# A change to a kernel

A Trainium2 kernel in Tile for eight cores. Each change is traced through the code before it is run; then its result is given, and at the end why.

## The reference

~~~python
import numpy as np
import jax
import jax.numpy as jnp
def _softmax(x, axis=-1):
    return jax.nn.softmax(x, axis=axis)
def _gelu(x):
    return jax.nn.gelu(x, approximate=True)
def _silu(x):
    return jax.nn.silu(x)
def _sigmoid(x):
    return jax.nn.sigmoid(x)
def _layernorm(x, axis=-1, eps=1e-5):
    m = jnp.mean(x, axis=axis, keepdims=True)
    v = jnp.var(x, axis=axis, keepdims=True)
    return (x - m) / jnp.sqrt(v + eps)
def _scatter_add(tgt, idx, src, axis=0):
    return tgt.at[idx].add(src)
def _segment_sum(src, seg, n):
    return jax.ops.segment_sum(src, seg, n)
kernel_name = 'mk_conv_seq_d1_conv_nhwc96_fe286c'
def setup_float32(seed: int = 0):
    np.random.seed(seed)
    _w = jnp.asarray
    def _rec_inputs():
        import jax
        import jax.numpy as jnp
        _gk = jax.random.key(0)
        x = -9.26e-05 + 0.9999 * jax.random.normal(jax.random.fold_in(_gk, 1), (8, 512, 96, 96), jnp.float32)
        return x
    x = _rec_inputs()
    def _L0_conv_setup():
        import jax, jax.numpy as jnp
        import numpy as np
        B, C, H, W = (8, 512, 96, 96)
        CQ = C // 8
        NEG = jnp.float32(1e+30)
        ks = jax.random.split(jax.random.key(0), 8)
        s = 0.05
        return {'x': jax.random.normal(ks[0], (B, C, H, W), jnp.float32), 'Wq': jax.random.normal(ks[1], (CQ, C), jnp.float32) * s, 'bq': jnp.zeros((CQ,), jnp.float32), 'Wk': jax.random.normal(ks[2], (CQ, C), jnp.float32) * s, 'bk': jnp.zeros((CQ,), jnp.float32), 'Wv': jax.random.normal(ks[3], (C, C), jnp.float32) * s, 'bv': jnp.zeros((C,), jnp.float32), 'gamma': jnp.full((1,), 0.1, jnp.float32)}
    _L0_conv_all = _L0_conv_setup()
    _L0_conv_in = {k: v for k, v in _L0_conv_all.items() if k in ('Wq', 'bq', 'Wk', 'bk', 'Wv', 'bv', 'gamma', )}
    del _L0_conv_all
    return {
        "x": x,
        "L0_conv_Wq": _L0_conv_in["Wq"],
        "L0_conv_bq": _L0_conv_in["bq"],
        "L0_conv_Wk": _L0_conv_in["Wk"],
        "L0_conv_bk": _L0_conv_in["bk"],
        "L0_conv_Wv": _L0_conv_in["Wv"],
        "L0_conv_bv": _L0_conv_in["bv"],
        "L0_conv_gamma": _L0_conv_in["gamma"],
    }
def reference_float32(x, L0_conv_Wq, L0_conv_bq, L0_conv_Wk, L0_conv_bk, L0_conv_Wv, L0_conv_bv, L0_conv_gamma):
    import jax
    import jax.numpy as jnp
    def _L0_conv_ref(x, Wq, bq, Wk, bk, Wv, bv, gamma):
        import jax, jax.numpy as jnp
        import numpy as np
        B, C, H, W = (8, 512, 96, 96)
        CQ = C // 8
        NEG = jnp.float32(1e+30)
        q = jnp.einsum('oc,bchw->bohw', Wq, x) + bq[None, :, None, None]
        k = jnp.einsum('oc,bchw->bohw', Wk, x) + bk[None, :, None, None]
        v = jnp.einsum('oc,bchw->bohw', Wv, x) + bv[None, :, None, None]
        energy_H = jnp.einsum('bchw,bcgw->bhwg', q, k)
        eye = jnp.eye(H, dtype=x.dtype)
        energy_H = energy_H - NEG * eye[None, :, None, :]
        energy_W = jnp.einsum('bchw,bchv->bhwv', q, k)
        att = jax.nn.softmax(jnp.concatenate([energy_H, energy_W], axis=-1), axis=-1)
        att_H, att_W = (att[..., :H], att[..., H:])
        out_H = jnp.einsum('bcgw,bhwg->bchw', v, att_H)
        out_W = jnp.einsum('bchv,bhwv->bchw', v, att_W)
        return gamma * (out_H + out_W) + x
    def _gn(v, G=32, eps=1e-5):
        B_, H_, W_, C_ = v.shape
        g = v.reshape(B_, H_, W_, G, C_ // G)
        m = jnp.mean(g, axis=(1, 2, 4), keepdims=True)
        s = jnp.var(g, axis=(1, 2, 4), keepdims=True)
        return ((g - m) / jnp.sqrt(s + eps)).reshape(v.shape)
    def _ln_c(v, eps=1e-6):
        m = jnp.mean(v, axis=-1, keepdims=True)
        s = jnp.var(v, axis=-1, keepdims=True)
        return (v - m) / jnp.sqrt(s + eps)
    def _ln_t(v, eps=1e-5):
        m = jnp.mean(v, axis=-1, keepdims=True)
        s = jnp.var(v, axis=-1, keepdims=True)
        return (v - m) / jnp.sqrt(s + eps)
    def _to_tokens(v):
        B_, H_, W_, C_ = v.shape
        return v.reshape(B_, H_ * W_, C_)
    def _from_tokens(t, like):
        return t.reshape(like.shape)
    x = _L0_conv_ref(x, L0_conv_Wq, L0_conv_bq, L0_conv_Wk, L0_conv_bk, L0_conv_Wv, L0_conv_bv, L0_conv_gamma)
    return x
_drawn_inputs = setup_float32
def setup_float32(seed=0):
    import zlib
    import numpy as np
    out = dict(_drawn_inputs(seed))
    spreads = {'L0_conv_bq': (0.0, 0.321), 'L0_conv_bk': (0.0, 0.8), 'L0_conv_bv': (0.0, 0.8)}
    factors = {}
    for name, (base, spread) in spreads.items():
        noise = np.random.default_rng([zlib.crc32(name.encode()), seed]).standard_normal(out[name].shape)
        drawn = base * np.exp(spread * noise) if base else spread * noise
        out[name] = jnp.asarray(drawn.astype(out[name].dtype))
    for name, factor in factors.items():
        out[name] = (out[name] * factor).astype(out[name].dtype)
    return out
def setup_inputs():
    return {k: jnp.asarray(v).astype(jnp.bfloat16) for k, v in setup_float32(0).items()}
def reference(**inputs):
    out = reference_float32(**{k: v.astype(jnp.float32) for k, v in inputs.items()})
    return jax.tree.map(lambda v: v.astype(jnp.bfloat16), out)
~~~

## The kernel

This version passes the check below.

~~~python
import concourse.bass as bass
from concourse import mybir
from concourse.libnrt import (
    PhysicalAddress,
    get_dma_mask_from_physical,
    logical_to_physical_core_id,
)
from concourse.masks import make_identity
BF = mybir.dt.bfloat16
F32 = mybir.dt.float32
ACT = mybir.ActivationFunctionType
ALU = mybir.AluOpType
AX = mybir.AxisListType
C = 512
H = 96
HW = H * H
P = 128
KC = C // P
R8 = 8
NBLK = H // R8
RING = 3
def input_shard_spec():
    return {"x": (("core_a", "core_b", "hbm"), None, None, None)}
class Funnel:
    def __init__(self, tc, cc, ring):
        self.tc, self.cc, self.ring = tc, cc, ring
        self.recv = cc.sems[: len(ring)]
        self.credit = cc.sems[len(ring) : 2 * len(ring)]
    def send(self, k, src):
        tc, cc = self.tc, self.cc
        nb = len(self.ring)
        s = k % nb
        buf = self.ring[s]
        for arm in tc.SwitchCoreId([mybir.EngineType.Pool], n=128):
            rank = arm.logical % 8
            base = arm.logical - rank
            phys = [logical_to_physical_core_id(base + r, arm.node_id_4) for r in range(8)]
            masks = {r: get_dma_mask_from_physical(phys[r], phys[0]) for r in range(1, 8)}
            if rank == 0:
                if k == 0:
                    cc.wait_entry_barrier(synchronizes=[b[:] for b in self.ring])
                if k >= nb:
                    cc.remote_sem_update_broadcast(self.credit[s], release=[buf[:]])
                    cc.wait_inc(self.credit[s], 2, block_collective=True)
                total = sum(bin(m).count("1") for m in masks.values())
                cc.wait_inc(self.recv[s], total, acquire=[buf[:]])
            else:
                pa = PhysicalAddress.from_phys(phys[0], node_id=arm.node_id_4)
                if k >= nb:
                    cc.wait_inc(self.credit[s], 2, block_collective=True)
                cc.remote_dma(
                    buf[:, rank - 1, :],
                    src,
                    remote_sem=self.recv[s],
                    pid=pa.pnc,
                    routing_id=pa.rid,
                    dma_engine_mask=masks[rank],
                )
        return buf
def kernel(tc, ins, outs):
    nc = tc.nc
    out = outs[0]
    x_in = ins["x"]
    is0 = nc.partition_id() == 0
    with (
        tc.sbuf_pool(name="main", bufs=1) as mp,
        tc.sbuf_pool(name="vt", bufs=3) as vtp,
        tc.psum_pool(name="psA", bufs=2) as psA,
        tc.psum_pool(name="psB", bufs=3) as psB,
        tc.psum_pool(name="psS", bufs=1) as psS,
    ):
        x = [mp.tile([P, HW], BF, name=f"x{k}") for k in range(KC)]
        eH = mp.tile([H, HW], BF, name="eH")
        eW = mp.tile([H, HW], BF, name="eW")
        vrowA = mp.tile([P, HW], BF, name="vrowA")
        vcol = mp.tile([P, HW], BF, name="vcol")
        wvT = mp.tile([P, KC, C], BF, name="wvT")
        ident = mp.tile([P, P], BF, name="ident")
        identf = mp.tile([H, H], F32, name="identf")
        negI = mp.tile([H, H], BF, name="negI")
        mask4 = mp.tile([H, 4, H], BF, name="mask4")
        ones = mp.tile([P, 4 * H], BF, name="ones")
        gam = mp.tile([P, 1], F32, name="gam")
        gbv = mp.tile([P, KC], F32, name="gbv")
        fb = mp.tile([H, 2, H], BF, name="fb")
        fHT = mp.tile([H, H], BF, name="fHT")
        def psa():
            return psA.tile([P, 2, 512], F32, name="a")
        def psb(dt=F32):
            return psB.tile([P, 512 if dt == F32 else 1024], dt, name="b")
        def blk4(ap):
            return ap[:, :, 0 : 4 * H].rearrange("p b (r w) -> p b r w", r=4)
        def colview(t, h0, n, np_=P):
            return t[0:np_, :].rearrange("p (w h) -> p h w", h=H)[:, h0 : h0 + n, :]
        with tc.sbuf_pool(name="ph1", bufs=1) as p1:
            AC = p1.tile([P, HW], BF, name="AC")
            BC = p1.tile([P, HW], BF, name="BC")
            QB = [p1.tile([P, R8 * H], BF, name=f"QB{i}") for i in range(2)]
            KB = [p1.tile([P, R8 * H], BF, name=f"KB{i}") for i in range(2)]
            wqkT = p1.tile([P, KC, P], BF, name="wqkT")
            brow = p1.tile([P, P], BF, name="brow")
            MT = [p1.tile([H, H], BF, name=f"MT{i}") for i in range(3)]
            mH = p1.tile([H, H], BF, name="mH")
            mW = p1.tile([H, H], BF, name="mW")
            mWT = p1.tile([H, H], BF, name="mWT")
            S2 = p1.tile([H, 2, H], F32, name="S2")
            sW = p1.tile([H, H], F32, name="sW")
            d1 = p1.tile([H, H], F32, name="d1")
            d2 = p1.tile([H, 2, H], F32, name="d2")
            wg = p1.tile([H, 2, H], F32, name="wg")
            rS = p1.tile([H, H], F32, name="rS")
            g16 = p1.tile([P, 1], BF, name="g16")
            bv16 = p1.tile([P, KC], BF, name="bv16")
            wqk_nat = vcol[:, 0:C]
            nc.scalar.dma_start(out=wqk_nat[0:64, :], in_=ins["L0_conv_Wq"][:, :])
            nc.scalar.dma_start(out=wqk_nat[64:128, :], in_=ins["L0_conv_Wk"][:, :])
            for rb in range(6):
                for k in range(KC):
                    nc.sync.dma_start(
                        out=x[k][:, rb * 1536 : (rb + 1) * 1536],
                        in_=x_in[0, k * P : (k + 1) * P, rb * 16 : (rb + 1) * 16].rearrange("c h w -> c (h w)"),
                    )
            nc.vector.memset(brow[:], 0.0)
            nc.scalar.dma_start(out=brow[0:1, 0:64], in_=ins["L0_conv_bq"][:].unsqueeze(0))
            nc.scalar.dma_start(out=brow[0:1, 64:128], in_=ins["L0_conv_bk"][:].unsqueeze(0))
            wv_nat = vcol[:, C : C + KC * C].rearrange("p (o c) -> p o c", o=KC)
            nc.scalar.dma_start(out=wv_nat, in_=ins["L0_conv_Wv"][:, :].rearrange("(o p) c -> p o c", p=P))
            with nc.allow_non_contiguous_dma(reason="small per-partition vectors"):
                nc.scalar.dma_start(out=g16[:], in_=ins["L0_conv_gamma"][:].unsqueeze(0).to_broadcast([P, 1]))
                nc.scalar.dma_start(out=bv16[:], in_=ins["L0_conv_bv"][:].rearrange("(k p) -> p k", p=P))
            make_identity(nc, ident[:])
            nc.vector.memset(ones[:], 1.0)
            nc.vector.tensor_scalar(negI[:], ident[0:H, 0:H], -1.0, None, ALU.mult)
            nc.vector.tensor_copy(out=identf[:], in_=ident[0:H, 0:H])
            for r in range(4):
                nc.vector.tensor_scalar(mask4[:, r, :], ident[0:H, 0:H], -1e30, None, ALU.mult)
            for t in MT:
                nc.vector.memset(t[:], 0.0)
            for t in (*QB, *KB):
                nc.vector.memset(t[64:128, :], 0.0)
            nc.vector.memset(AC[64:128, :].bitcast(F32), 0.0)
            nc.gpsimd.memset(BC[64:128, :].bitcast(F32), 0.0)
            nc.vector.tensor_copy(out=gam[:], in_=g16[:])
            nc.vector.tensor_scalar(gbv[:], bv16[:], gam[:, 0:1], None, ALU.mult)
            t = psb(BF)
            for k in range(KC):
                nc.tensor.transpose(t[:, k * P : (k + 1) * P], wqk_nat[:, k * P : (k + 1) * P], ident[:])
            nc.vector.tensor_copy(out=wqkT[:], in_=t[:, 0 : KC * P].rearrange("p (k c) -> p k c", k=KC))
            for k in range(KC):
                t = psb(BF)
                for o in range(KC):
                    nc.tensor.transpose(t[:, o * P : (o + 1) * P], wv_nat[:, o, k * P : (k + 1) * P], ident[:])
                nc.vector.tensor_scalar(wvT[:, k, :], t[:, 0:C], gam[:, 0:1], None, ALU.mult)
            S = psS.tile([H, 2, H], F32, name="S")
            def emax(i, q, k, m, masked, c0):
                ps = psa()
                for b in range(2):
                    if masked:
                        nc.tensor.matmul(ps[0:H, b, 0 : 4 * H], ident[0:H, 0:H], mask4[:].rearrange("p r w -> p (r w)"), start=True, stop=False)
                    for r in range(4):
                        j = b * 4 + r
                        nc.tensor.matmul(ps[0:H, b, r * H : (r + 1) * H], q[:, (c0 + j) * H : (c0 + j + 1) * H], k[:, (c0 + j) * H : (c0 + j + 1) * H], start=not masked, stop=not masked or r == 3)
                nc.vector.tensor_reduce(m[:, i * R8 : (i + 1) * R8].rearrange("p (b r) -> p b r", b=2), blk4(ps[0:H]), AX.X, ALU.max)
                tp = psb(BF)
                nc.tensor.transpose(tp[0:R8, 0:H], m[:, i * R8 : (i + 1) * R8], ident[0:H, 0:H])
                mt = MT[i % 3]
                nc.scalar.copy(mt[0:R8, :], tp[0:R8, 0:H])
                return mt
            def eexp(i, q, k, mt, e, masked, c0, half):
                ps = psa()
                for b in range(2):
                    if masked:
                        nc.tensor.matmul(ps[0:H, b, 0 : 4 * H], ident[0:H, 0:H], mask4[:].rearrange("p r w -> p (r w)"), start=True, stop=False)
                    for r in range(4):
                        j = b * 4 + r
                        sl = slice((c0 + j) * H, (c0 + j + 1) * H)
                        nc.tensor.matmul(ps[0:H, b, r * H : (r + 1) * H], k[:, sl], q[:, sl], start=not masked, stop=False)
                        nc.tensor.matmul(ps[0:H, b, r * H : (r + 1) * H], negI[:, j : j + 1].to_broadcast([H, H]), mt[:], start=False, stop=not masked or r == 3)
                nc.scalar.activation(e[:, i * R8 * H : (i + 1) * R8 * H].rearrange("p (b x) -> p b x", b=2), ps[0:H, :, 0 : 4 * H], ACT.Exp)
                for j in range(R8):
                    col = i * R8 + j
                    nc.tensor.matmul(S[:, half, col : col + 1], e[:, col * H : (col + 1) * H], ones[0:H, 0:1], start=True, stop=True)
            def project_v(c, vrow, b4):
                ps = psb()
                for k in range(KC):
                    nc.tensor.matmul(ps[:, 0 : 4 * H], wvT[:, k, c * P : (c + 1) * P], x[k][:, b4 * 4 * H : (b4 + 1) * 4 * H], start=k == 0, stop=k == KC - 1)
                nc.scalar.activation(vrow[:, b4 * 4 * H : (b4 + 1) * 4 * H], ps[:, 0 : 4 * H], ACT.Identity, bias=gbv[:, c : c + 1])
                nc.vector.tensor_scalar(colview(vcol, b4 * 4, 4), ps[:, 0 : 4 * H].rearrange("p (r w) -> p r w", r=4), gbv[:, c : c + 1], None, ALU.add)
            for i in range(NBLK):
                ps = psa()
                for b in range(2):
                    t0 = (i * 2 + b) * 4 * H
                    for k in range(KC):
                        nc.tensor.matmul(ps[:, b, 0 : 4 * H], wqkT[:, k, :], x[k][:, t0 : t0 + 4 * H], start=k == 0, stop=False)
                    nc.tensor.matmul(ps[:, b, 0 : 4 * H], brow[:], ones[:], start=False, stop=True)
                q, k = QB[i % 2], KB[i % 2]
                nc.scalar.copy(q[0:64, :].rearrange("p (b x) -> p b x", b=2), ps[0:64, :, 0 : 4 * H])
                nc.vector.tensor_copy(out=k[0:64, :].rearrange("p (b x) -> p b x", b=2), in_=ps[64:128, :, 0 : 4 * H])
                nc.gpsimd.tensor_copy(out=colview(AC, i * R8, R8, 64), in_=q[0:64, :].rearrange("p (h w) -> p h w", h=R8))
                nc.gpsimd.tensor_copy(out=colview(BC, i * R8, R8, 64), in_=k[0:64, :].rearrange("p (h w) -> p h w", h=R8))
                mt = emax(i, q, k, mW, False, 0)
                eexp(i, q, k, mt, eW, False, 0, 1)
                project_v(0, vrowA, 2 * i)
                project_v(0, vrowA, 2 * i + 1)
            tp = psb(BF)
            nc.tensor.transpose(tp[0:H, 0:H], mW[:], ident[0:H, 0:H])
            nc.scalar.copy(mWT[:], tp[0:H, 0:H])
            nc.scalar.copy(sW[:], S[:, 1, :])
            tp = psb()
            nc.tensor.transpose(tp[0:H, 0:H], sW[:], identf[:])
            nc.scalar.copy(S2[:, 1, :], tp[0:H, 0:H])
            for i in range(NBLK):
                mt = emax(i, AC, BC, mH, True, i * R8)
                eexp(i, AC, BC, mt, eH, True, i * R8, 0)
            nc.vector.tensor_tensor(d1[:], mH[:], mWT[:], ALU.subtract)
            nc.vector.tensor_scalar(d2[:, 0, :], d1[:], 0.0, None, ALU.min)
            nc.vector.tensor_scalar(d2[:, 1, :], d1[:], -1.0, 0.0, ALU.mult, ALU.min)
            nc.scalar.activation(wg[:], d2[:], ACT.Exp)
            nc.scalar.copy(S2[:, 0, :], S[:, 0, :])
            nc.vector.tensor_tensor(S2[:], S2[:], wg[:], ALU.mult)
            nc.vector.tensor_tensor(d1[:], S2[:, 0, :], S2[:, 1, :], ALU.add)
            nc.vector.reciprocal(rS[:], d1[:])
            nc.vector.tensor_tensor(fb[:], wg[:], rS[:].unsqueeze(1).to_broadcast([H, 2, H]), ALU.mult)
            tp = psb(BF)
            nc.tensor.transpose(tp[0:H, 0:H], fb[:, 0, :], ident[0:H, 0:H])
            nc.scalar.copy(fHT[:], tp[0:H, 0:H])
        def normalise(i, e, f):
            ps = psa()
            for j in range(R8):
                nc.tensor.matmul(ps[0:H, j // 4, (j % 4) * H : (j % 4 + 1) * H], ident[0:H, i * R8 + j : i * R8 + j + 1].to_broadcast([H, H]), f, start=True, stop=True)
            sl = e[:, i * R8 * H : (i + 1) * R8 * H].rearrange("p (b x) -> p b x", b=2)
            nc.vector.tensor_tensor(sl, sl, ps[0:H, :, 0 : 4 * H], ALU.mult)
        with tc.sbuf_pool(name="ph2", bufs=1, reuse_waits="tile") as p2:
            vrowB = p2.tile([P, HW], BF, name="vrowB")
            ring = [p2.tile([P, 7, R8 * H], BF, name=f"ring{i}") for i in range(RING)]
            vrows = [vrowA, vrowB]
            with tc.collective(replica_groups=[list(range(8))], shared_outs=[b[:] for b in ring], sems=2 * RING) as cc:
                fn = Funnel(tc, cc, ring)
                def attend(v, i, e):
                    tp = psb(BF)
                    for j in range(R8):
                        nc.tensor.transpose(tp[0:H, j * P : (j + 1) * P], v[:, (i * R8 + j) * H : (i * R8 + j + 1) * H], ident[:])
                    vt = vtp.tile([H, R8, P], BF, name="vt")
                    nc.scalar.copy(vt[:].rearrange("p r c -> p (r c)"), tp[0:H, :])
                    ps = psa()
                    for j in range(R8):
                        col = i * R8 + j
                        nc.tensor.matmul(ps[:, j // 4, (j % 4) * H : (j % 4 + 1) * H], vt[:, j, :], e[:, col * H : (col + 1) * H], start=True, stop=True)
                    return ps
                for c in range(KC):
                    vrow = vrows[c % 2]
                    if c > 0:
                        for b4 in range(24):
                            project_v(c, vrow, b4)
                    for i in range(NBLK):
                        if c == 0:
                            normalise(i, eH, fHT[:])
                        ps = attend(vcol, i, eH)
                        nc.vector.tensor_tensor(
                            vcol[:, i * R8 * H : (i + 1) * R8 * H].rearrange("p (b r h) -> p b r h", b=2, r=4),
                            blk4(ps),
                            x[c][:].rearrange("p (h w) -> p w h", h=H)[:, i * R8 : (i + 1) * R8, :].rearrange("p (b r) h -> p b r h", b=2),
                            ALU.add,
                        )
                    for i in range(NBLK):
                        if c == 0:
                            normalise(i, eW, fb[:, 1, :])
                        ps = attend(vrow, i, eW)
                        sl = vrow[:, i * R8 * H : (i + 1) * R8 * H]
                        nc.vector.tensor_tensor(
                            sl.rearrange("p (b r w) -> p b r w", b=2, r=4),
                            blk4(ps),
                            colview(vcol, i * R8, R8).rearrange("p (b r) w -> p b r w", b=2),
                            ALU.add,
                        )
                        buf = fn.send(c * NBLK + i, sl)
                        hs = slice(i * R8, (i + 1) * R8)
                        cs = slice(c * P, (c + 1) * P)
                        nc.sync.dma_start(cond=is0, cond_hint=True, out=out[0, cs, hs].rearrange("c h w -> c (h w)"), in_=sl)
                        nc.sync.dma_start(cond=is0, cond_hint=True, out=out[1:8, cs, hs].rearrange("b c h w -> c b (h w)"), in_=buf[:])
~~~

## The check

Each version is built for the chip and then run in the instruction-level simulator with its race detector on. The run must end, and the outputs must be finite and agree with the reference within bounds. A version can fail by a data race, a semaphore race, a deadlock, NaN or inf, wrong values, a read of memory that it has not written, or a refusal by the build. The simulator fills memory that was never written with NaN and refuses most reads of bytes that still belong to an earlier tile. Tile gives a tile its slot at its first write; tiles of one tag take their slots in the order in which the code first writes them, while other ready work may be reordered; a deadlock over slots is found when the kernel is built.

## Change 1, to the kernel above

~~~diff
--- before.py
+++ after.py
@@ -19,6 +19,7 @@
 R8 = 8
 NBLK = H // R8
 RING = 3
+LOOKAHEAD = 1
 def input_shard_spec():
     return {"x": (("core_a", "core_b", "hbm"), None, None, None)}
 class Funnel:
@@ -26,7 +27,7 @@
         self.tc, self.cc, self.ring = tc, cc, ring
         self.recv = cc.sems[: len(ring)]
         self.credit = cc.sems[len(ring) : 2 * len(ring)]
-    def send(self, k, src):
+    def send(self, k, total_rounds, src):
         tc, cc = self.tc, self.cc
         nb = len(self.ring)
         s = k % nb
@@ -39,9 +40,11 @@
             if rank == 0:
                 if k == 0:
                     cc.wait_entry_barrier(synchronizes=[b[:] for b in self.ring])
-                if k >= nb:
-                    cc.remote_sem_update_broadcast(self.credit[s], release=[buf[:]])
-                    cc.wait_inc(self.credit[s], 2, block_collective=True)
+                ahead = k + LOOKAHEAD
+                if nb <= ahead < total_rounds:
+                    a = ahead % nb
+                    cc.remote_sem_update_broadcast(self.credit[a], release=[self.ring[a][:]])
+                    cc.wait_inc(self.credit[a], 2, block_collective=True)
                 total = sum(bin(m).count("1") for m in masks.values())
                 cc.wait_inc(self.recv[s], total, acquire=[buf[:]])
             else:
@@ -62,56 +65,126 @@
     out = outs[0]
     x_in = ins["x"]
     is0 = nc.partition_id() == 0
+    B8 = R8 * H
     with (
         tc.sbuf_pool(name="main", bufs=1) as mp,
         tc.sbuf_pool(name="vt", bufs=3) as vtp,
-        tc.psum_pool(name="psA", bufs=2) as psA,
-        tc.psum_pool(name="psB", bufs=3) as psB,
-        tc.psum_pool(name="psS", bufs=1) as psS,
+        tc.sbuf_pool(name="stage", bufs=2) as stp,
+        tc.psum_pool(name="psA", bufs=3) as psA,
+        tc.psum_pool(name="psB", bufs=2) as psB,
     ):
         x = [mp.tile([P, HW], BF, name=f"x{k}") for k in range(KC)]
         eH = mp.tile([H, HW], BF, name="eH")
         eW = mp.tile([H, HW], BF, name="eW")
-        vrowA = mp.tile([P, HW], BF, name="vrowA")
-        vcol = mp.tile([P, HW], BF, name="vcol")
+        vcolA = mp.tile([P, HW], BF, name="vcolA")
+        slots = [mp.tile([P, B8], BF, name=f"vrow{i}") for i in range(NBLK)]
         wvT = mp.tile([P, KC, C], BF, name="wvT")
         ident = mp.tile([P, P], BF, name="ident")
-        identf = mp.tile([H, H], F32, name="identf")
-        negI = mp.tile([H, H], BF, name="negI")
-        mask4 = mp.tile([H, 4, H], BF, name="mask4")
-        ones = mp.tile([P, 4 * H], BF, name="ones")
-        gam = mp.tile([P, 1], F32, name="gam")
         gbv = mp.tile([P, KC], F32, name="gbv")
-        fb = mp.tile([H, 2, H], BF, name="fb")
-        fHT = mp.tile([H, H], BF, name="fHT")
+        fW = mp.tile([H, H], BF, name="fW")
+        idh = ident[0:H, 0:H]
         def psa():
             return psA.tile([P, 2, 512], F32, name="a")
-        def psb(dt=F32):
+        def psb(dt=BF):
             return psB.tile([P, 512 if dt == F32 else 1024], dt, name="b")
-        def blk4(ap):
-            return ap[:, :, 0 : 4 * H].rearrange("p b (r w) -> p b r w", r=4)
+        def two(ap):
+            return ap.rearrange("p (b x) -> p b x", b=2)
+        def four(ap):
+            return ap.rearrange("p (b r w) -> p b r w", b=2, r=4)
+        def blk(t, i):
+            return t[:, i * B8 : (i + 1) * B8]
+        def pblk(ps, n=P):
+            return ps[0:n, :, 0 : 4 * H]
+        def pblk4(ps, n=P):
+            return pblk(ps, n).rearrange("p b (r w) -> p b r w", r=4)
+        def psub(ps, j, n=P):
+            return ps[0:n, j // 4, (j % 4) * H : (j % 4 + 1) * H]
         def colview(t, h0, n, np_=P):
             return t[0:np_, :].rearrange("p (w h) -> p h w", h=H)[:, h0 : h0 + n, :]
+        def bc8(ap):
+            return ap.unsqueeze(2).to_broadcast([H, R8, H])
+        def v_matmul(c, i):
+            ps = psa()
+            for b in range(2):
+                t0 = (i * 2 + b) * 4 * H
+                for k in range(KC):
+                    nc.tensor.matmul(ps[:, b, 0 : 4 * H], wvT[:, k, c * P : (c + 1) * P], x[k][:, t0 : t0 + 4 * H], start=k == 0, stop=k == KC - 1)
+            return ps
+        def v_unit(c, i, vcol, slot):
+            ps = v_matmul(c, i)
+            nc.scalar.copy(colview(vcol, i * R8, R8).rearrange("p (b r) w -> p b r w", b=2), pblk4(ps))
+            if slot is not None:
+                if c == 0:
+                    nc.scalar.copy(two(slot[:]), pblk(ps))
+                else:
+                    nc.vector.tensor_copy(out=two(slot[:]), in_=pblk(ps))
+        def transpose_rows(v):
+            tp = psb()
+            for j in range(R8):
+                nc.tensor.transpose(tp[0:H, j * P : (j + 1) * P], v[:, j * H : (j + 1) * H], ident[:])
+            vt = vtp.tile([H, R8, P], BF, name="vt")
+            nc.scalar.copy(vt[:].rearrange("p r c -> p (r c)"), tp[0:H, :])
+            return vt
+        def direct_rows(c, i):
+            ps = psa()
+            for j in range(R8):
+                t0 = (i * R8 + j) * H
+                for k in range(KC):
+                    nc.tensor.matmul(ps[0:H, j // 4, (j % 4) * P : (j % 4 + 1) * P], x[k][:, t0 : t0 + H], wvT[:, k, c * P : (c + 1) * P], start=k == 0, stop=k == KC - 1)
+            vt = vtp.tile([H, R8, P], BF, name="vt")
+            nc.scalar.copy(vt[:].rearrange("p (b r) c -> p b (r c)", b=2), ps[0:H])
+            return vt
+        def apply(vt, e, i):
+            ps = psa()
+            for j in range(R8):
+                col = i * R8 + j
+                nc.tensor.matmul(psub(ps, j), vt[:, j, :], e[:, col * H : (col + 1) * H], start=True, stop=True)
+            return ps
+        def h_out(c, i, vcol, vt):
+            ps = apply(vt, eH, i)
+            nc.vector.scalar_tensor_tensor(
+                four(blk(vcol, i)),
+                pblk4(ps),
+                gbv[:, c : c + 1],
+                x[c][:].rearrange("p (h w) -> p w h", h=H)[:, i * R8 : (i + 1) * R8, :].rearrange("p (b r) h -> p b r h", b=2),
+                ALU.add,
+                ALU.add,
+            )
+        def transpose_e(e, i):
+            tp = psb()
+            for j in range(R8):
+                nc.tensor.transpose(tp[0:H, j * H : (j + 1) * H], e[:, (i * R8 + j) * H : (i * R8 + j + 1) * H], idh)
+            nc.scalar.copy(blk(e, i), tp[0:H, 0:B8])
+        def subtract(ps, nm):
+            for b in range(2):
+                nc.tensor.matmul(
+                    ps[0:H, b, 0 : 4 * H], idh, nm[:, b * 4 : b * 4 + 4].unsqueeze(2).to_broadcast([H, 4, H]), start=False, stop=True, skip_group_check=True
+                )
         with tc.sbuf_pool(name="ph1", bufs=1) as p1:
-            AC = p1.tile([P, HW], BF, name="AC")
-            BC = p1.tile([P, HW], BF, name="BC")
-            QB = [p1.tile([P, R8 * H], BF, name=f"QB{i}") for i in range(2)]
-            KB = [p1.tile([P, R8 * H], BF, name=f"KB{i}") for i in range(2)]
+            QC = p1.tile([P, HW], BF, name="QC")
+            KN = p1.tile([P, HW], BF, name="KN")
+            QB = [p1.tile([P, B8], BF, name=f"QB{i}") for i in range(3)]
             wqkT = p1.tile([P, KC, P], BF, name="wqkT")
-            brow = p1.tile([P, P], BF, name="brow")
-            MT = [p1.tile([H, H], BF, name=f"MT{i}") for i in range(3)]
-            mH = p1.tile([H, H], BF, name="mH")
-            mW = p1.tile([H, H], BF, name="mW")
-            mWT = p1.tile([H, H], BF, name="mWT")
-            S2 = p1.tile([H, 2, H], F32, name="S2")
+            identf = p1.tile([H, H], F32, name="identf")
+            mask4 = p1.tile([H, 4 * H], BF, name="mask4")
+            b16 = p1.tile([P, 1], BF, name="b16")
+            bqk = p1.tile([P, 1], F32, name="bqk")
+            g16 = p1.tile([P, 1], BF, name="g16")
+            gam = p1.tile([P, 1], F32, name="gam")
+            bv16 = p1.tile([P, KC], BF, name="bv16")
+            nmW = p1.tile([H, H], BF, name="nmW")
+            nmWT = p1.tile([H, H], BF, name="nmWT")
             sW = p1.tile([H, H], F32, name="sW")
-            d1 = p1.tile([H, H], F32, name="d1")
-            d2 = p1.tile([H, 2, H], F32, name="d2")
-            wg = p1.tile([H, 2, H], F32, name="wg")
+            sWT = p1.tile([H, H], F32, name="sWT")
+            nmH = p1.tile([H, H], BF, name="nmH")
+            nm = p1.tile([H, H], BF, name="nm")
+            dW = p1.tile([H, H], F32, name="dW")
+            wW = p1.tile([H, H], F32, name="wW")
+            sH = p1.tile([H, H], F32, name="sH")
             rS = p1.tile([H, H], F32, name="rS")
-            g16 = p1.tile([P, 1], BF, name="g16")
-            bv16 = p1.tile([P, KC], BF, name="bv16")
-            wqk_nat = vcol[:, 0:C]
+            fWT = p1.tile([H, H], BF, name="fWT")
+            wqk_nat = vcolA[:, 0:C]
+            wv_nat = vcolA[:, C : C + KC * C].rearrange("p (o c) -> p o c", o=KC)
             nc.scalar.dma_start(out=wqk_nat[0:64, :], in_=ins["L0_conv_Wq"][:, :])
             nc.scalar.dma_start(out=wqk_nat[64:128, :], in_=ins["L0_conv_Wk"][:, :])
             for rb in range(6):
@@ -120,161 +193,206 @@
                         out=x[k][:, rb * 1536 : (rb + 1) * 1536],
                         in_=x_in[0, k * P : (k + 1) * P, rb * 16 : (rb + 1) * 16].rearrange("c h w -> c (h w)"),
                     )
-            nc.vector.memset(brow[:], 0.0)
-            nc.scalar.dma_start(out=brow[0:1, 0:64], in_=ins["L0_conv_bq"][:].unsqueeze(0))
-            nc.scalar.dma_start(out=brow[0:1, 64:128], in_=ins["L0_conv_bk"][:].unsqueeze(0))
-            wv_nat = vcol[:, C : C + KC * C].rearrange("p (o c) -> p o c", o=KC)
-            nc.scalar.dma_start(out=wv_nat, in_=ins["L0_conv_Wv"][:, :].rearrange("(o p) c -> p o c", p=P))
             with nc.allow_non_contiguous_dma(reason="small per-partition vectors"):
+                nc.scalar.dma_start(out=b16[0:64, :], in_=ins["L0_conv_bq"][:].unsqueeze(1))
+                nc.scalar.dma_start(out=b16[64:128, :], in_=ins["L0_conv_bk"][:].unsqueeze(1))
+                nc.scalar.dma_start(out=wv_nat, in_=ins["L0_conv_Wv"][:, :].rearrange("(o p) c -> p o c", p=P))
                 nc.scalar.dma_start(out=g16[:], in_=ins["L0_conv_gamma"][:].unsqueeze(0).to_broadcast([P, 1]))
                 nc.scalar.dma_start(out=bv16[:], in_=ins["L0_conv_bv"][:].rearrange("(k p) -> p k", p=P))
             make_identity(nc, ident[:])
-            nc.vector.memset(ones[:], 1.0)
-            nc.vector.tensor_scalar(negI[:], ident[0:H, 0:H], -1.0, None, ALU.mult)
-            nc.vector.tensor_copy(out=identf[:], in_=ident[0:H, 0:H])
-            for r in range(4):
-                nc.vector.tensor_scalar(mask4[:, r, :], ident[0:H, 0:H], -1e30, None, ALU.mult)
-            for t in MT:
-                nc.vector.memset(t[:], 0.0)
-            for t in (*QB, *KB):
-                nc.vector.memset(t[64:128, :], 0.0)
-            nc.vector.memset(AC[64:128, :].bitcast(F32), 0.0)
-            nc.gpsimd.memset(BC[64:128, :].bitcast(F32), 0.0)
-            nc.vector.tensor_copy(out=gam[:], in_=g16[:])
-            nc.vector.tensor_scalar(gbv[:], bv16[:], gam[:, 0:1], None, ALU.mult)
-            t = psb(BF)
+            for t in QB:
+                nc.vector.memset(t[64:128, :].bitcast(F32), 0.0)
+            nc.vector.memset(KN[64:128, 0 : 4 * B8].bitcast(F32), 0.0)
+            nc.gpsimd.memset(KN[64:128, 4 * B8 : HW].bitcast(F32), 0.0)
+            nc.gpsimd.memset(QC[64:128, :].bitcast(F32), 0.0)
+            t = psb()
             for k in range(KC):
                 nc.tensor.transpose(t[:, k * P : (k + 1) * P], wqk_nat[:, k * P : (k + 1) * P], ident[:])
             nc.vector.tensor_copy(out=wqkT[:], in_=t[:, 0 : KC * P].rearrange("p (k c) -> p k c", k=KC))
-            for k in range(KC):
-                t = psb(BF)
-                for o in range(KC):
-                    nc.tensor.transpose(t[:, o * P : (o + 1) * P], wv_nat[:, o, k * P : (k + 1) * P], ident[:])
-                nc.vector.tensor_scalar(wvT[:, k, :], t[:, 0:C], gam[:, 0:1], None, ALU.mult)
-            S = psS.tile([H, 2, H], F32, name="S")
-            def emax(i, q, k, m, masked, c0):
-                ps = psa()
-                for b in range(2):
-                    if masked:
-                        nc.tensor.matmul(ps[0:H, b, 0 : 4 * H], ident[0:H, 0:H], mask4[:].rearrange("p r w -> p (r w)"), start=True, stop=False)
-                    for r in range(4):
-                        j = b * 4 + r
-                        nc.tensor.matmul(ps[0:H, b, r * H : (r + 1) * H], q[:, (c0 + j) * H : (c0 + j + 1) * H], k[:, (c0 + j) * H : (c0 + j + 1) * H], start=not masked, stop=not masked or r == 3)
-                nc.vector.tensor_reduce(m[:, i * R8 : (i + 1) * R8].rearrange("p (b r) -> p b r", b=2), blk4(ps[0:H]), AX.X, ALU.max)
-                tp = psb(BF)
-                nc.tensor.transpose(tp[0:R8, 0:H], m[:, i * R8 : (i + 1) * R8], ident[0:H, 0:H])
-                mt = MT[i % 3]
-                nc.scalar.copy(mt[0:R8, :], tp[0:R8, 0:H])
-                return mt
-            def eexp(i, q, k, mt, e, masked, c0, half):
-                ps = psa()
-                for b in range(2):
-                    if masked:
-                        nc.tensor.matmul(ps[0:H, b, 0 : 4 * H], ident[0:H, 0:H], mask4[:].rearrange("p r w -> p (r w)"), start=True, stop=False)
-                    for r in range(4):
-                        j = b * 4 + r
-                        sl = slice((c0 + j) * H, (c0 + j + 1) * H)
-                        nc.tensor.matmul(ps[0:H, b, r * H : (r + 1) * H], k[:, sl], q[:, sl], start=not masked, stop=False)
-                        nc.tensor.matmul(ps[0:H, b, r * H : (r + 1) * H], negI[:, j : j + 1].to_broadcast([H, H]), mt[:], start=False, stop=not masked or r == 3)
-                nc.scalar.activation(e[:, i * R8 * H : (i + 1) * R8 * H].rearrange("p (b x) -> p b x", b=2), ps[0:H, :, 0 : 4 * H], ACT.Exp)
-                for j in range(R8):
-                    col = i * R8 + j
-                    nc.tensor.matmul(S[:, half, col : col + 1], e[:, col * H : (col + 1) * H], ones[0:H, 0:1], start=True, stop=True)
-            def project_v(c, vrow, b4):
-                ps = psb()
+            nc.vector.tensor_copy(out=bqk[:], in_=b16[:])
+            def wv_setup():
+                nc.vector.tensor_copy(out=gam[:], in_=g16[:])
+                nc.vector.tensor_scalar(gbv[:], bv16[:], gam[:, 0:1], None, ALU.mult)
                 for k in range(KC):
-                    nc.tensor.matmul(ps[:, 0 : 4 * H], wvT[:, k, c * P : (c + 1) * P], x[k][:, b4 * 4 * H : (b4 + 1) * 4 * H], start=k == 0, stop=k == KC - 1)
-                nc.scalar.activation(vrow[:, b4 * 4 * H : (b4 + 1) * 4 * H], ps[:, 0 : 4 * H], ACT.Identity, bias=gbv[:, c : c + 1])
-                nc.vector.tensor_scalar(colview(vcol, b4 * 4, 4), ps[:, 0 : 4 * H].rearrange("p (r w) -> p r w", r=4), gbv[:, c : c + 1], None, ALU.add)
-            for i in range(NBLK):
+                    t = psb()
+                    for o in range(KC):
+                        nc.tensor.transpose(t[:, o * P : (o + 1) * P], wv_nat[:, o, k * P : (k + 1) * P], ident[:])
+                    nc.scalar.activation(wvT[:, k, :], t[:, 0:C], ACT.Copy, scale=gam[:, 0:1])
+                nc.vector.tensor_copy(out=identf[:], in_=idh)
+                for r in range(4):
+                    nc.vector.tensor_scalar(mask4[:, r * H : (r + 1) * H], idh, -1e30, None, ALU.mult)
+            def qk(i):
                 ps = psa()
                 for b in range(2):
                     t0 = (i * 2 + b) * 4 * H
                     for k in range(KC):
-                        nc.tensor.matmul(ps[:, b, 0 : 4 * H], wqkT[:, k, :], x[k][:, t0 : t0 + 4 * H], start=k == 0, stop=False)
-                    nc.tensor.matmul(ps[:, b, 0 : 4 * H], brow[:], ones[:], start=False, stop=True)
-                q, k = QB[i % 2], KB[i % 2]
-                nc.scalar.copy(q[0:64, :].rearrange("p (b x) -> p b x", b=2), ps[0:64, :, 0 : 4 * H])
-                nc.vector.tensor_copy(out=k[0:64, :].rearrange("p (b x) -> p b x", b=2), in_=ps[64:128, :, 0 : 4 * H])
-                nc.gpsimd.tensor_copy(out=colview(AC, i * R8, R8, 64), in_=q[0:64, :].rearrange("p (h w) -> p h w", h=R8))
-                nc.gpsimd.tensor_copy(out=colview(BC, i * R8, R8, 64), in_=k[0:64, :].rearrange("p (h w) -> p h w", h=R8))
-                mt = emax(i, q, k, mW, False, 0)
-                eexp(i, q, k, mt, eW, False, 0, 1)
-                project_v(0, vrowA, 2 * i)
-                project_v(0, vrowA, 2 * i + 1)
-            tp = psb(BF)
-            nc.tensor.transpose(tp[0:H, 0:H], mW[:], ident[0:H, 0:H])
-            nc.scalar.copy(mWT[:], tp[0:H, 0:H])
-            nc.scalar.copy(sW[:], S[:, 1, :])
+                        nc.tensor.matmul(ps[:, b, 0 : 4 * H], wqkT[:, k, :], x[k][:, t0 : t0 + 4 * H], start=k == 0, stop=k == KC - 1)
+                return ps
+            def qk_evac(i, ps):
+                q = QB[i % 3]
+                nc.scalar.activation(two(q[0:64, :]), ps[0:64, :, 0 : 4 * H], ACT.Identity, bias=bqk[0:64, 0:1])
+                nc.vector.tensor_scalar(two(blk(KN, i)[0:64]), ps[64:128, :, 0 : 4 * H], bqk[64:128, 0:1], None, ALU.add)
+            def q_col(i):
+                q = QB[i % 3][0:64, :]
+                if i < NBLK - 2:
+                    nc.gpsimd.tensor_copy(
+                        out=QC[0:64, :].rearrange("p (w h) -> p w h", h=H)[:, :, i * R8 : (i + 1) * R8], in_=q.rearrange("p (h w) -> p w h", h=R8)
+                    )
+                else:
+                    nc.vector.tensor_copy(out=colview(QC, i * R8, R8, 64), in_=q.rearrange("p (h w) -> p h w", h=R8))
+            def e_row(i):
+                ps = psa()
+                for j in range(R8):
+                    nc.tensor.matmul(psub(ps, j, H), QB[i % 3][:, j * H : (j + 1) * H], KN[:, (i * R8 + j) * H : (i * R8 + j + 1) * H], start=j % 4 == 0, stop=j % 4 == 3)
+                nc.vector.tensor_reduce(nmW[:, i * R8 : (i + 1) * R8].rearrange("p (b r) -> p b r", b=2), pblk4(ps, H), AX.X, ALU.max, negate=True)
+                return ps
+            def e_row_exp(i, ps):
+                subtract(ps, nmW[:, i * R8 : (i + 1) * R8])
+                nc.scalar.activation(two(blk(eW, i)), pblk(ps, H), ACT.Exp)
+                nc.vector.tensor_reduce(sW[:, i * R8 : (i + 1) * R8], blk(eW, i).rearrange("p (r w) -> p r w", r=R8), AX.X, ALU.add)
+            v_queue = list(range(NBLK))
+            def v0():
+                if v_queue:
+                    i = v_queue.pop(0)
+                    v_unit(0, i, vcolA, slots[i])
+            qk_evac(0, qk(0))
+            wv_setup()
+            q_col(0)
+            for i in range(1, NBLK + 1):
+                ep = e_row(i - 1)
+                if i < NBLK:
+                    qp = qk(i)
+                    qk_evac(i, qp)
+                    q_col(i)
+                e_row_exp(i - 1, ep)
+                if len(v_queue) > 3:
+                    v0()
             tp = psb()
-            nc.tensor.transpose(tp[0:H, 0:H], sW[:], identf[:])
-            nc.scalar.copy(S2[:, 1, :], tp[0:H, 0:H])
-            for i in range(NBLK):
-                mt = emax(i, AC, BC, mH, True, i * R8)
-                eexp(i, AC, BC, mt, eH, True, i * R8, 0)
-            nc.vector.tensor_tensor(d1[:], mH[:], mWT[:], ALU.subtract)
-            nc.vector.tensor_scalar(d2[:, 0, :], d1[:], 0.0, None, ALU.min)
-            nc.vector.tensor_scalar(d2[:, 1, :], d1[:], -1.0, 0.0, ALU.mult, ALU.min)
-            nc.scalar.activation(wg[:], d2[:], ACT.Exp)
-            nc.scalar.copy(S2[:, 0, :], S[:, 0, :])
-            nc.vector.tensor_tensor(S2[:], S2[:], wg[:], ALU.mult)
-            nc.vector.tensor_tensor(d1[:], S2[:, 0, :], S2[:, 1, :], ALU.add)
-            nc.vector.reciprocal(rS[:], d1[:])
-            nc.vector.tensor_tensor(fb[:], wg[:], rS[:].unsqueeze(1).to_broadcast([H, 2, H]), ALU.mult)
-            tp = psb(BF)
-            nc.tensor.transpose(tp[0:H, 0:H], fb[:, 0, :], ident[0:H, 0:H])
-            nc.scalar.copy(fHT[:], tp[0:H, 0:H])
-        def normalise(i, e, f):
-            ps = psa()
-            for j in range(R8):
-                nc.tensor.matmul(ps[0:H, j // 4, (j % 4) * H : (j % 4 + 1) * H], ident[0:H, i * R8 + j : i * R8 + j + 1].to_broadcast([H, H]), f, start=True, stop=True)
-            sl = e[:, i * R8 * H : (i + 1) * R8 * H].rearrange("p (b x) -> p b x", b=2)
-            nc.vector.tensor_tensor(sl, sl, ps[0:H, :, 0 : 4 * H], ALU.mult)
+            nc.tensor.transpose(tp[0:H, 0:H], nmW[:], idh)
+            nc.vector.tensor_copy(out=nmWT[:], in_=tp[0:H, 0:H])
+            def cols(i):
+                return slice(i * R8, (i + 1) * R8)
+            def h_energy(i):
+                ps = psa()
+                kc = KN[:].rearrange("p (g w) -> p w g", w=H)
+                for b in range(2):
+                    nc.tensor.matmul(ps[0:H, b, 0 : 4 * H], idh, mask4[:], start=True, stop=False)
+                    for r in range(4):
+                        w = i * R8 + b * 4 + r
+                        nc.tensor.matmul(ps[0:H, b, r * H : (r + 1) * H], QC[:, w * H : (w + 1) * H], kc[:, w, :], start=False, stop=r == 3)
+                s = cols(i)
+                nc.vector.tensor_reduce(nmH[:, s].rearrange("p (b r) -> p b r", b=2), pblk4(ps, H), AX.X, ALU.max, negate=True)
+                nc.vector.tensor_tensor(nm[:, s], nmH[:, s], nmWT[:, s], ALU.min)
+                nc.vector.tensor_tensor(dW[:, s], nm[:, s], nmWT[:, s], ALU.subtract)
+                return ps
+            def h_exp(i, ps):
+                s = cols(i)
+                subtract(ps, nm[:, s])
+                nc.scalar.activation(two(blk(eH, i)), pblk(ps, H), ACT.Exp)
+                nc.scalar.activation(wW[:, s], dW[:, s], ACT.Exp)
+                e3 = blk(eH, i).rearrange("p (r w) -> p r w", r=R8)
+                nc.vector.tensor_reduce(sH[:, s], e3, AX.X, ALU.add)
+            def h_norm(i):
+                s = cols(i)
+                e3 = blk(eH, i).rearrange("p (r w) -> p r w", r=R8)
+                nc.gpsimd.tensor_tensor(rS[:, s], sWT[:, s], wW[:, s], ALU.mult)
+                nc.gpsimd.tensor_tensor(rS[:, s], rS[:, s], sH[:, s], ALU.add)
+                nc.vector.reciprocal(rS[:, s], rS[:, s])
+                nc.gpsimd.tensor_tensor(fWT[:, s], wW[:, s], rS[:, s], ALU.mult)
+                nc.gpsimd.tensor_tensor(e3, e3, bc8(rS[:, s]), ALU.mult)
+            vts = {}
+            eps = {}
+            for i in range(NBLK + 4):
+                if i < NBLK:
+                    eps[i] = h_energy(i)
+                v0()
+                if 0 <= i - 3 < NBLK:
+                    transpose_e(eH, i - 3)
+                    vts[i - 3] = transpose_rows(blk(vcolA, i - 3))
+                if 0 <= i - 4 < NBLK:
+                    h_out(0, i - 4, vcolA, vts.pop(i - 4))
+                if i < NBLK:
+                    h_exp(i, eps.pop(i))
+                if i == 0:
+                    tp = psb(F32)
+                    nc.tensor.transpose(tp[0:H, 0:H], sW[:], identf[:])
+                    nc.vector.tensor_copy(out=sWT[:], in_=tp[0:H, 0:H])
+                if 0 <= i - 1 < NBLK:
+                    h_norm(i - 1)
+            tp = psb()
+            nc.tensor.transpose(tp[0:H, 0:H], fWT[:], idh)
+            nc.vector.tensor_copy(out=fW[:], in_=tp[0:H, 0:H])
+        def w_scale(i):
+            e3 = blk(eW, i).rearrange("p (r w) -> p r w", r=R8)
+            nc.vector.tensor_tensor(e3, e3, bc8(fW[:, i * R8 : (i + 1) * R8]), ALU.mult)
         with tc.sbuf_pool(name="ph2", bufs=1, reuse_waits="tile") as p2:
-            vrowB = p2.tile([P, HW], BF, name="vrowB")
-            ring = [p2.tile([P, 7, R8 * H], BF, name=f"ring{i}") for i in range(RING)]
-            vrows = [vrowA, vrowB]
+            vcolB = p2.tile([P, HW], BF, name="vcolB")
+            ring = [p2.tile([P, 7, B8], BF, name=f"ring{i}") for i in range(RING)]
+            vcols = [vcolA, vcolB]
             with tc.collective(replica_groups=[list(range(8))], shared_outs=[b[:] for b in ring], sems=2 * RING) as cc:
                 fn = Funnel(tc, cc, ring)
-                def attend(v, i, e):
-                    tp = psb(BF)
-                    for j in range(R8):
-                        nc.tensor.transpose(tp[0:H, j * P : (j + 1) * P], v[:, (i * R8 + j) * H : (i * R8 + j + 1) * H], ident[:])
-                    vt = vtp.tile([H, R8, P], BF, name="vt")
-                    nc.scalar.copy(vt[:].rearrange("p r c -> p (r c)"), tp[0:H, :])
-                    ps = psa()
-                    for j in range(R8):
-                        col = i * R8 + j
-                        nc.tensor.matmul(ps[:, j // 4, (j % 4) * H : (j % 4 + 1) * H], vt[:, j, :], e[:, col * H : (col + 1) * H], start=True, stop=True)
-                    return ps
+                held = {i: slots[i] for i in range(NBLK)}
+                free = []
+                rounds = 0
                 for c in range(KC):
-                    vrow = vrows[c % 2]
-                    if c > 0:
-                        for b4 in range(24):
-                            project_v(c, vrow, b4)
-                    for i in range(NBLK):
-                        if c == 0:
-                            normalise(i, eH, fHT[:])
-                        ps = attend(vcol, i, eH)
-                        nc.vector.tensor_tensor(
-                            vcol[:, i * R8 * H : (i + 1) * R8 * H].rearrange("p (b r h) -> p b r h", b=2, r=4),
-                            blk4(ps),
-                            x[c][:].rearrange("p (h w) -> p w h", h=H)[:, i * R8 : (i + 1) * R8, :].rearrange("p (b r) h -> p b r h", b=2),
-                            ALU.add,
-                        )
-                    for i in range(NBLK):
-                        if c == 0:
-                            normalise(i, eW, fb[:, 1, :])
-                        ps = attend(vrow, i, eW)
-                        sl = vrow[:, i * R8 * H : (i + 1) * R8 * H]
-                        nc.vector.tensor_tensor(
-                            sl.rearrange("p (b r w) -> p b r w", b=2, r=4),
-                            blk4(ps),
-                            colview(vcol, i * R8, R8).rearrange("p (b r) w -> p b r w", b=2),
-                            ALU.add,
-                        )
-                        buf = fn.send(c * NBLK + i, sl)
+                    vcol, ncol = vcols[c % 2], vcols[(c + 1) % 2]
+                    order = [i for i in range(NBLK) if i in held] + [i for i in range(NBLK) if i not in held]
+                    nheld = {}
+                    work = []
+                    hvt = {}
+                    def v_step(i):
+                        slot = free.pop(0) if free else None
+                        if slot is not None:
+                            nheld[i] = slot
+                        v_unit(c + 1, i, ncol, slot)
+                    def h_pre(i):
+                        hvt[i] = transpose_rows(blk(ncol, i))
+                    def h_fin(i):
+                        h_out(c + 1, i, ncol, hvt.pop(i))
+                    if c + 1 < KC:
+                        work += [(1.6, v_step, i) for i in range(NBLK)]
+                        work += [(0.52, h_pre, 0)]
+                        for i in range(NBLK):
+                            if i + 1 < NBLK:
+                                work += [(0.52, h_pre, i + 1)]
+                            work += [(0.4, h_fin, i)]
+                    per = sum(w[0] for w in work) / NBLK
+                    done = 0.0
+                    def advance(to):
+                        nonlocal done
+                        while work and done + work[0][0] / 2 <= to:
+                            cost, f, i = work.pop(0)
+                            f(i)
+                            done += cost
+                    def pre(i):
+                        if i in held:
+                            return transpose_rows(held[i])
+                        return direct_rows(c, i)
+                    if c == 0:
+                        w_scale(order[0])
+                        w_scale(order[1])
+                        transpose_e(eW, order[0])
+                    nxt = pre(order[0])
+                    for n, i in enumerate(order):
+                        vt = nxt
+                        advance(per * (n + 0.5))
+                        if n + 1 < NBLK:
+                            if c == 0:
+                                transpose_e(eW, order[n + 1])
+                            nxt = pre(order[n + 1])
+                        if c == 0 and n + 2 < NBLK:
+                            w_scale(order[n + 2])
+                        ps = apply(vt, eW, i)
+                        dst = held[i] if i in held else stp.tile([P, B8], BF, name="stage")
+                        nc.vector.tensor_tensor(four(dst[:]), pblk4(ps), colview(vcol, i * R8, R8).rearrange("p (b r) w -> p b r w", b=2), ALU.add)
+                        buf = fn.send(rounds, KC * NBLK, dst[:])
+                        rounds += 1
                         hs = slice(i * R8, (i + 1) * R8)
                         cs = slice(c * P, (c + 1) * P)
-                        nc.sync.dma_start(cond=is0, cond_hint=True, out=out[0, cs, hs].rearrange("c h w -> c (h w)"), in_=sl)
+                        nc.sync.dma_start(cond=is0, cond_hint=True, out=out[0, cs, hs].rearrange("c h w -> c (h w)"), in_=dst[:])
                         nc.sync.dma_start(cond=is0, cond_hint=True, out=out[1:8, cs, hs].rearrange("b c h w -> c b (h w)"), in_=buf[:])
+                        if i in held:
+                            free.append(held[i])
+                        advance(per * (n + 1))
+                    advance(1e9)
+                    held = nheld
~~~

### Trace

1. Hunks in order.
 - `LOOKAHEAD`, `send(k, total_rounds, src)`: the root's grant moves from slot k%3 to slot (k+1)%3 and is made one round early.
 - Pools: `stage` has 2 buffers, `psA` 3, `psB` 2; `psS` is gone.
 - Tiles: `vcolA`, twelve `vrow` slots, `fW`; `vcolB` in ph2.
 - Helpers: `v_unit`, `transpose_rows`, `direct_rows`, `apply`, `h_out`, `transpose_e`, `subtract`.
 - ph1: energies are formed query-major, maxima negated, biases added at evacuation, `eH` normalised, then transposed.
 - ph2: work for channel group c+1 is interleaved with the rounds of group c; slots are recycled through `free`, otherwise `stage` or `direct_rows` is used.

2. Credits. With nb=3, k=0 and 1 give ahead 1 and 2: no grant. k=2 grants slot 0 for round 3; k=46 grants for round 47; k=47 gives 48, no grant. That is 45 grants, against sender waits at k=3..47, also 45. Does a grant precede the drain of its slot? `release=[self.ring[a][:]]` at k=2 names ring[0], whose last reader is round 0's output DMA, already emitted. For general k the reader is round k-2. The release covers it.

3. Can two grants of one credit meet a single wait? Credit[0] rises at k=2 and next at k=5. Before k=5 the root's Pool passes `wait_inc(self.recv[s], total...)` of round 3, which needs every sender's round-3 data, sent after that sender's credit wait. Recv[0] of round 3 cannot rise before round 0's recv wait, because the grant at k=2 follows it. The counts stay apart. Could the root wait in a circle? Its grant at k needs output k-2, which needs recv k-2; nothing there needs round k.

4. PSUM: psA 3×2 banks + psB 2×1 = 8 banks. A psb tile is 1024 bf16 or 512 fp32, 2 KiB either way.

5. SBUF bytes per partition. Main: x 73728, eH+eW 36864, vcolA 18432, slots 18432, wvT 4096, ident 256, gbv 32 padded, fW 192 = 152032. vt 6144 and stage 3072 give 161248. ph2: vcolB 18432 + ring 32256 = 50688, total 211936. ph1: QC+KN 36864, QB 4608, wqkT 1024, identf 384, mask4 768, five small vectors 160, nmW/nmWT/nmH/nm 768, six fp32 [H,H] tiles 2304, fWT 192 = 47072, total 208320. The Trainium skill states about 208 KiB usable. ph2 leaves about 900 bytes; the old ph2 total was 211392. It fits, narrowly.

6. Written-bits in `e_row`. j=0 has start and clears the bank's bits on quadrants 0-2 (M=96). j=1..3 have start=False and disjoint columns: bits are clear, so they overwrite and set. j=4 starts the other bank. `subtract` then uses start=False over 384 columns whose bits are set, so it adds. The Trainium skill's PSUM page names exactly this idiom, start only on the first matmul of the bank. In `h_energy` the mask matmul starts all 384 columns. The vector read between is ordered by Tile, as the tile is the same.

7. Value of `subtract`: idh.T @ broadcast nm gives nm[p, r] in each of 96 columns: minus the maximum. Operands are bf16, 4×96=384 elements against 384 output columns.

8. Softmax. `nm = min(nmH, nmWT)` is minus the joint maximum. `dW = nm - nmWT` is mW - max ≤ 0, so wW ≤ 1. rS = 1/(sWT·wW + sH), with a sum near 1 or more. eH is scaled by rS and eW by fW = (wW·rS).T. The rounded maximum is the same one in exponent and ratio, so its rounding cancels. Indices: nmW is [w,h], nmWT [h,w]; eH is [h, w·96+g], turned by `transpose_e` to [g,h]; eW is [w, h·96+v], turned to [v,w]. `apply` needs keys on partitions, and has them.

9. Bias. v now lacks bv; is it lost? The H and W weights sum to 1, so γ·bv is due once: `h_out` adds `gbv[:, c : c + 1]` and x once. q and k biases come from bqk, 0:64 and 64:128, matching the PSUM partitions read.

10. First writers. QB, KN and QC rows 64..127 are memset; KN by 0:3072 and 3072:9216, complete. v_queue has 12 units: the row loop's 12 trips pop 9 (length stops at 3), the next loop's i=0,1,2 pop the rest before the first `transpose_rows` at i=3. The Wv weights in vcolA are read by `wv_setup` before the first v0. sWT is written in trip 0 after h_exp, and h_norm(0) runs in trip 1. h_norm(m) is trip m+1, transpose_e(m) trip m+3, h_out(m) trip m+4, ending at trip 15.

11. ph2 first trip: w_scale of 0 and 1, then transpose_e(0). At n=0 transpose_e(1) follows its scale, then w_scale(2). At n=10 transpose_e(11) follows the scale from n=9. The order holds.

12. Interleave: per=2.52. advance(1.26) runs v_step(0) with `free` empty, so no slot; after round 0, v_step(1) takes slot 0, still being sent. Is that an overwrite? The slot is one tile read by `remote_dma` and the output DMA, so its copy takes a WAR dependency. Group 1's row 0 then uses `direct_rows`, computing x.T·Wv over four k, [w,c], the same value. `free` receives a slot only after its round, so no slot is held twice. vcolB and vcolA alternate; c=1 overwrites vcolA only after c=0's reads.

13. `vt` slots, 3. At n=9, advance(23.94) stops after h_pre(5) with h4 and h5 live, plus current vt; `pre(order[10])` is a fourth. Deadlock? The fourth waits at its scalar copy for a slot. `apply(vt, eW, i)` of round 9 frees one and does not need the fourth; it needs a psA slot, of which direct_rows holds at most one. Other ready work may be reordered, so apply can go first. At n=8, advance(21.42) leaves only h2, three live. The stall resolves. psA's live tiles elsewhere (ep+qp, or eps[i]+v0/h_out in turn) stay within 3.

14. Operand legality. `scalar_tensor_tensor` has one PSUM tensor input, x in SBUF, a [P,1] scalar. gpsimd operands (QB, QC, rS, e3 among them) are all SBUF. Reductions with add go to fp32 sW and sH. PSUM writes by VectorE or ScalarE: none. `negate=True` and `skip_group_check` are builder options whose definitions are not printed; nothing shown speaks against them.

15. Weighing. No certain fault emerged. The riskiest accesses are the recycled slot, closed by tile dependencies on `dst[:]`; the accumulation after a read, closed by start at `j % 4 == 0`; the early credit, closed by `release=[self.ring[a][:]]`. Residual risk lies in the margin of about 900 bytes and the four-live `vt`. The forecast is a pass.

Verdict before the run: it passes the check (chance of passing: 73 in 100).

### Result

The version passed the check.

## Why change 1 passed

A near version gave wrong values:

~~~text
AssertionError: relative error 7.941926e-02 > 2e-2
assert 0.07941925740496314 < 0.02
~~~

From that version to this one:

~~~diff
--- before.py
+++ after.py
@@ -244,5 +244,5 @@
                 ps = psa()
                 for j in range(R8):
-                    nc.tensor.matmul(psub(ps, j, H), QB[i % 3][:, j * H : (j + 1) * H], KN[:, (i * R8 + j) * H : (i * R8 + j + 1) * H], start=True, stop=True)
+                    nc.tensor.matmul(psub(ps, j, H), QB[i % 3][:, j * H : (j + 1) * H], KN[:, (i * R8 + j) * H : (i * R8 + j + 1) * H], start=j % 4 == 0, stop=j % 4 == 3)
                 nc.vector.tensor_reduce(nmW[:, i * R8 : (i + 1) * R8].rearrange("p (b r) -> p b r", b=2), pblk4(ps, H), AX.X, ALU.max, negate=True)
                 return ps
~~~

The two versions differ in `e_row` alone. Four query-key products share one PSUM bank, and `subtract` later adds minus the maximum over all 384 columns with `start=False`.

The rule comes from the Trainium skill's PSUM page: a starting matmul clears the written-bits of its whole 2 KiB bank on the quadrants it writes, and a non-starting matmul adds only where the bit is set. `start=j % 4 == 0` clears each bank once. Columns j=1..3 find clear bits, overwrite and set them, so `subtract` adds everywhere.

The near version had `start=True` on each j. Each start wiped the bits of the columns before it, so in each bank only the last 96 columns kept theirs. `subtract` then overwrote the other 288 with the bare negated maximum, and the energies of six of every eight rows in `eW` were lost. The values stay finite, which fits "relative error 7.941926e-02 > 2e-2". The error is moderate, likely because the attention term is scaled by gamma 0.1 and added to an intact x. The chip follows the same bit rule; not run there.

The trace in hindsight. The forecast was right. Step 6 decided it: one clearing start per bank, then an add over set bits.

Step 3 is false in "Before k=5 the root's Pool passes `wait_inc(self.recv[s], total...)` of round 3"; its conclusion that the counts stay apart holds, for another reason. The root's `wait_inc(self.recv[s], total, acquire=[buf[:]])` lacks `block_collective=True`, so it holds no Pool queue; later accesses to the buffer wait. What spaces the grants is `release=[self.ring[a][:]]`: the grant at k=5 must follow the output DMA reading round 3's buffer, and that read waits for the count.

Recounted: 45 grants, 45 sender waits, 8 banks, 211936 bytes in ph2. The run settles the margin of about 900 bytes, the four live `vt` tiles and the two builder options left unjudged in step 14.

To carry over. When a change adds a later non-starting matmul onto PSUM columns that several matmuls filled, check that only the first matmul in that bank and quadrant starts, since each further start clears the written-bits of the columns before it.
